# A change to a kernel

A Trainium2 kernel in raw Bass. Each change is traced through the code before it is run; then its result is given, and at the end why.

## The inputs

From the reference program:

~~~python
kernel_name = 'mk_metaformer_d4_conv_nchw256_r4_7f0809'
~~~

The reference program's inputs, by name, type and shape:

~~~text
x: float32 [8, 64, 32, 32]
L0_conv_w_qkv: float32 [768, 64]
L0_conv_w_out: float32 [64, 256]
L0_conv_b_out: float32 [64]
L0_ffn_Wg: float32 [64, 8]
L0_ffn_bg: float32 [8]
L0_ffn_W1: float32 [8, 64, 256]
L0_ffn_b1: float32 [8, 256]
L0_ffn_W2: float32 [8, 256, 64]
L0_ffn_b2: float32 [8, 64]
L1_conv_W: float32 [64, 64]
L1_conv_b: float32 [64]
L1_ffn_gate_w: float32 [64, 8]
L1_ffn_gate_b: float32 [8]
L1_ffn_W1: float32 [8, 64, 128]
L1_ffn_b1: float32 [8, 128]
L1_ffn_W2: float32 [8, 128, 64]
L1_ffn_b2: float32 [8, 64]
L2_conv_ln_w: float32 [64]
L2_conv_ln_b: float32 [64]
L2_conv_skip_scale: float32 [1]
L2_conv_proj_w: float32 [64, 64]
L2_conv_proj_b: float32 [64]
L2_conv_W_in: float32 [8, 66]
L2_conv_conv_w: float32 [48, 1, 3]
L2_conv_conv_b: float32 [48]
L2_conv_dt_bias: float32 [2]
L2_conv_A_log: float32 [2]
L2_conv_D: float32 [2]
L2_conv_rms_w: float32 [16]
L2_conv_W_out: float32 [16, 8]
L2_ffn_Wg: float32 [64, 8]
L2_ffn_bg: float32 [8]
L2_ffn_W1: float32 [8, 64, 256]
L2_ffn_b1: float32 [8, 256]
L2_ffn_W2: float32 [8, 256, 64]
L2_ffn_b2: float32 [8, 64]
L3_conv_w_reduce: float32 [64, 64]
L3_conv_w_span: float32 [9, 64]
L3_conv_gamma: float32 [64]
L3_conv_beta: float32 [64]
L3_ffn_Wr: float32 [64, 8]
L3_ffn_br: float32 [8]
L3_ffn_ln_g: float32 [8, 64]
L3_ffn_ln_b: float32 [8, 64]
L3_ffn_W1: float32 [8, 64, 256]
L3_ffn_b1: float32 [8, 256]
L3_ffn_W2: float32 [8, 256, 64]
L3_ffn_b2: float32 [8, 64]
~~~

## The kernel

This version passes the check below. Parts that the changes do not touch are left out, as marked.

~~~python
from contextlib import ExitStack
import numpy as np
import concourse.bass as bass
from concourse import mybir
FP32 = mybir.dt.float32
I32 = mybir.dt.int32
BF16 = mybir.dt.bfloat16
ALU = mybir.AluOpType
ACT = mybir.ActivationFunctionType
AX = mybir.AxisListType
B, C, S = 8, 64, 1024
R = 2
P = R * C
Q = B // R
T = 512
NT = Q * S // T
E = 8
TOK = 128
JS = S // TOK
EARLY = 2
GW = R * E
SPLIT, DM, DIN, DST, NH, HD = 8, 8, 16, 16, 2, 8
# ... lines 23 to 37 left out
LN_EPS = 1e-5
# ... lines 39 to 54 left out
    at, out = 0, {}
# ... lines 56 to 62 left out
        self.sem, self.base = sem, 0
    def at(self, n):
        return n + self.base
class Chain:
    def __init__(self, eng, count, start=0):
        self.eng, self.count, self.start, self.n = eng, count, start, 0
    def step(self, ins):
        self.n += 1
        ins.then_inc(self.count.sem, 1)
        self.eng.wait_ge(self.count.sem, self.count.at(self.start + self.n))
def build(nc, x_dram, w_dram, seg_dram, out_dram):
    ctx = ExitStack()
    with ctx:
# ... lines 76 to 78 left out
        def count(name):
            counts.append(Count(ctx.enter_context(nc.semaphore(name))))
            return counts[-1]
        X = sb("X", [P, Q * S])
        XN = sb("XN", [P, Q * S])
        W = sb("W", [P, NCOLS])
        ARENA = sb("ARENA", [P, ARENA_N])
# ... lines 86 to 90 left out
        end_dram = nc.dram_tensor("scratch_end", (P, NCH), FP32, kind="Internal").ap()
        gate_dram = nc.dram_tensor("scratch_g", (len(HIDDEN), NT, R, E, T), FP32, kind="Internal").ap()
        PS = ctx.enter_context(nc.psum_tensor("PS", [P, 8, T], FP32))
        def w(name, lo=0, hi=None, rows=slice(None)):
            at, n = COLS[name]
            return W[rows, at + lo:at + (n if hi is None else hi)]
        def apart(eng):
            eng.wait_ge(loaded.sem, CREDIT + 48)
        def half(r):
            return slice(r * C, (r + 1) * C)
# ... lines 101 to 105 left out
            def take(self, *shape):
                n = int(np.prod(shape))
                ap = self.room[:, self.used:self.used + n]
                self.used += n
                assert self.used <= self.room.shape[1], self.used
                if len(shape) == 2:
                    ap = ap.rearrange("p (a b) -> p a b", b=shape[1])
                if len(shape) == 3:
                    ap = ap.rearrange("p (a b c) -> p a b c", b=shape[1], c=shape[2])
                return ap
# ... lines 116 to 223 left out
        m_proj = count("m_proj")
        m_rate = count("m_rate")
        m_silu = count("m_silu")
        m_soft = count("m_soft")
        m_stored = [count(f"m_stored{k}") for k in range(4)]
        m_conv = count("m_conv")
        o_done = count("o_done")
        o_input = [count(f"o_input{k}") for k in range(2)]
        o_mean = count("o_mean")
        o_normed = count("o_normed")
        o_out = count("o_out")
        o_root = count("o_root")
        o_squared = count("o_squared")
        p_done = count("p_done")
        s_chain = count("s_chain")
# ... lines 239 to 250 stand in the diff
        s_unit = count("s_unit")
        with nc.Block() as block:
            @block.sync
            def _(sp):
                xv = x_dram.rearrange("(q r) c s -> (r c) q s", r=R)
                for r in range(R):
                    src = x_dram.rearrange("(q r) c s -> r c q s", r=R)[r]
                    sp.dma_start(X[half(r), :].rearrange("c (q s) -> c q s", q=Q), src).then_inc(loaded.sem, 16)
                sp.dma_start(W[:, 0:FIRST], w_dram[:, 0:FIRST]).then_inc(loaded.sem, 16)
                sp.dma_start(W[:, FIRST:], w_dram[:, FIRST:]).then_inc(loaded_rest.sem, 16)
                sp.wait_ge(loaded.sem, CREDIT + 48)
            @block.gpsimd
            def _(pool):
                for c in counts:
                    pool.sem_inc(c.sem, CREDIT)
# ... lines 266 to 268 left out
        def tile(buf, t):
            return buf[:, bass.ds(t * T, T)]
        def layer_norm(dst, src, eps, affine=None, gain=1.0):
            a = Arena()
            CB, VB = 5, 3
            LEAD = 2
            SB = 4
            SQ, LOG, INV, NRM = a.take(SB, T), a.take(VB, T), a.take(VB, T), a.take(VB, T)
# ... lines 277 to 283 left out
            with nc.Block() as block:
                @block.tensor
                def _(pe):
# ... lines 287 to 291 left out
                    def vary(t):
# ... lines 293 to 296 left out
                        nc.tensor.matmul(PS[:, CB + t % VB, :], w("mean64"), SQ[:, t % SB, :],
# ... lines 298 to 300 left out
                def _(act):
                    act.preload_act_table_set(LN_EXP)
                    def square(t):
                        if t % 2 == 0:
                            act.wait_ge(ln_centered.sem, ln_centered.at(t + 1))
                            if t >= SB:
                                act.wait_ge(ln_varied.sem, ln_varied.at(t - SB + 1))
                            nc.scalar.activation(SQ[:, t % SB, :], PS[:, t % CB, :], ACT.Square)\
                                .then_inc(ln_even.sem, 1)
                    def log(t):
# ... lines 311 to 313 left out
                        nc.scalar.activation(LOG[:, t % VB, :], PS[:, CB + t % VB, :], ACT.Ln, bias=w(eps), scale=gain)\
                            .then_inc(ln_log.sem, 1)
                    def exp(t):
# ... lines 317 to 319 left out
                        nc.scalar.activation(INV[:, t % VB, :], LOG[:, t % VB, :], ACT.Exp, scale=-0.5)\
# ... lines 321 to 324 left out
                    skewed(LEAD, square, invert)
                @block.vector
                def _(dve):
                    def square(t):
                        if t % 2:
                            dve.wait_ge(ln_centered.sem, ln_centered.at(t + 1))
                            nc.vector.tensor_copy(COPY[:, t // 2, :], PS[:, t % CB, :]).then_inc(ln_copied.sem, 1)
                            if t >= SB:
                                dve.wait_ge(ln_varied.sem, ln_varied.at(t - SB + 1))
                            dve.wait_ge(ln_copied.sem, ln_copied.at(t // 2 + 1))
                            nc.vector.tensor_tensor(SQ[:, t % SB, :], PS[:, t % CB, :], COPY[:, t // 2, :], ALU.mult)\
                                .then_inc(ln_odd.sem, 1)
                    def scale(t):
# ... lines 338 to 347 left out
                    skewed(LEAD, square, scale)
# ... lines 349 to 361 left out
        def layer_norm_twice(once, twice, src):
            a = Arena()
            FLY = 4
            SQ, LOG, INV, LOG2, INV2 = (a.take(FLY, T) for _ in range(5))
            assert a.used <= ROUTED.start
            with nc.Block() as block:
# ... lines 368 to 379 left out
                def _(act):
                    act.preload_act_table_set(LN_EXP)
                    with act.Fori(0, NT // FLY) as i:
# ... lines 383 to 386 left out
                        for k in range(FLY):
# ... lines 388 to 390 left out
                            nc.scalar.activation(LOG2[:, k, :], PS[:, FLY + k, :], ACT.Ln, bias=w("eps10"),
                                                 scale=1.0 + LN_EPS).then_inc(ln_log.sem, 1)
# ... lines 393 to 411 left out
        def experts(layer, over_all=False, norms=1, router=None):
# ... lines 413 to 416 left out
            G = T // TOK
            GR = G * R
            a = Arena()
            XS, H = a.take(2, T), a.take(4, R * T)
            XE = a.take(2, T) if renorm else XS
            PAIRED = not norms
# ... lines 423 to 428 left out
            SQ, CEN, VAR, INV, NEWT = (a.take(T) if norms else None for _ in range(5))
# ... lines 430 to 440 left out
            if renorm:
                pe_at = {0: "center", 1: "vary", 3.5: "logits", 4: "center2", 5: "vary2", 6.5: "turn"}
                act_at = {0: "square", 4: "bend square2", 6.5: "rows"}
                dve_at = {-1: "keep", 0: "start 3", 1: "3 3 norm", 3: "first second", 4: "keep2 weigh gate start2 3",
                          5: "3 3 norm2"}
            elif norms == 1:
                pe_at = {0: "center", 1: "vary", 4.5: "logits", 6.5: "turn"}
                act_at = {0: "square", 5: "bend", 6.5: "rows"}
                dve_at = {-1: "keep", 0: "start 3", 1: "3", 2: "3 norm", 4: "first second", 5: "weigh gate"}
            else:
                pe_at = {0: "logits"}, {0: "turn", 1: "turn"}
                act_at = {2: "bend"}, {0: "rows", 1: "rows"}
                dve_at = {1: "first", 2: "second", 4: "weigh", 6: "gate"}
                if blocks == 2:
                    pe_at = {0: "logits"}, {0: "turn", 2: "turn"}
                    act_at = {3: "bend"}, {0: "rows", 2: "rows"}
                    dve_at = {1: "first", 2: "second", 4: "weigh", 5: "gate"}
# ... lines 458 to 460 left out
            with nc.Block() as block:
                @block.sync
                def _(sp):
# ... lines 464 to 476 left out
                    def input_of(t):
                        if t > 1:
                            sp.wait_ge(e_hidden.sem, e_hidden.at((t - 1) * NB))
                        sp.dma_start(XS[:, t % 2, :], XN[:, t * T:(t + 1) * T]).then_inc(e_input[t % 2].sem, 16)
# ... lines 481 to 515 left out
                def _(pe):
# ... lines 517 to 524 left out
                    def vary(p, k, n):
                        pe.wait_ge(ln_squared.sem, ln_squared.at(p * NORMS + (n + 1)))
                        mm(PS[:, SIDE, :], w("mean64"), SQ, start=True, stop=True).then_inc(ln_varied.sem, 1)
# ... lines 528 to 550 left out
                    def prepare(what, p, k):
                        if what == "center":
                            center(p, k, 0)
                        elif what == "vary":
                            vary(p, k, 0)
                        elif what == "logits":
                            logits(p, k)
                        elif what == "center2":
                            center(p, k, 1)
                        elif what == "vary2":
                            vary(p, k, 1)
                        elif what == "turn":
                            transpose(p, 0)
                    def up(t, k, b, turn=None):
                        if norms and b == 0:
                            pe.wait_ge(ln_normed.sem, ln_normed.at((t + 1) * NORMS))
                        if not norms and b == 0 and turn is not None:
                            pe.wait_ge(e_input[k].sem, e_input[k].at((turn + 1) * 16))
# ... lines 569 to 623 left out
                def _(act):
                    f = nc.scalar.activation
                    act.preload_act_table(ACT.Gelu)
                    def square(p, n):
                        act.wait_ge(ln_taken.sem, ln_taken.at(p * (2 * NORMS) + (2 * n + 1)))
                        f(SQ, CEN, ACT.Square).then_inc(ln_squared.sem, 1)
                    def bend(p):
                        act.wait_ge(g_ranked.sem, g_ranked.at(p + 1))
                        if over_all:
                            f(EX, EX, ACT.Tanh, scale=0.5).then_inc(g_bent.sem, 1)
                        else:
                            f(D, D, ACT.Tanh, scale=0.5).then_inc(g_bent.sem, 1)
                    def rows(p, k, first):
# ... lines 637 to 640 left out
                    def prepare(steps, p, k, first=False):
                        for what in steps.split():
                            if what == "square":
                                square(p, 0)
                            elif what == "bend":
                                bend(p)
                            elif what == "square2":
                                square(p, 1)
                            elif what == "rows":
                                rows(p, k, first)
# ... lines 651 to 692 left out
                def _(dve):
# ... lines 694 to 761 left out
                    def prepare_all(p, k):
                        chains = [Chain(dve, ln_newton, p * (NORMS * NEWTON) + n * NEWTON) for n in range(NORMS)]
                        norm = [0]
# ... lines 765 to 781 left out
                    def tile_of(t, k, i, ahead=True):
                        prepare = prepare_all(i + 1 if PAIRED else t + 1, 1 - k)
# ... lines 784 to 799 left out
                        v.tensor_tensor(tile(X, t), tile(X, t), SUM[:, k, :], ALU.add).then_inc(e_fold.sem, 1)
                    prepare = prepare_all(0, 0)
# ... lines 802 to 829 left out
        def deep_experts(layer, norms=1, router=None):
# ... lines 831 to 834 left out
            G = T // TOK
            GR = G * R
            a = Arena()
            BAT, UPS, HS = 4, 3, 6
            XS, H = a.take(2, T), a.take(HS, R * T)
# ... lines 840 to 844 left out
            SQ, CEN = (a.take(T) if norms else None for _ in range(2))
            VAR, INV, NEWT = (a.take(GR) for _ in range(3))
# ... lines 847 to 855 left out
            if norms:
# ... lines 857 to 859 left out
                pe_at = {0: "center", 0.5: "logits", 2: "scale", 3: "turn"}
                act_at = {(0, 1): "square", (1, 1): "widen", (2, 1): "bend", (3, 1): "rows"}
                dve_at = {-1: "keep", 1: "invert", 3: "rank norm", 4: "weigh"}
            else:
# ... lines 864 to 866 left out
                pe_at = {1: "logits", 3: "turn"}
                act_at = {(1, 3): "bend", (3, 1): "rows"}
                dve_at = {1: "rank", 3: "weigh"}
# ... lines 870 to 874 left out
            with nc.Block() as block:
                @block.sync
                def _(sp):
# ... lines 878 to 890 left out
                    def input_of(t):
                        if t > 1:
                            sp.wait_ge(e_hidden.sem, e_hidden.at((t - 1) * NB))
                        sp.dma_start(XS[:, t % 2, :], XN[:, t * T:(t + 1) * T]).then_inc(e_input[t % 2].sem, 16)
# ... lines 895 to 918 left out
                def _(pe):
# ... lines 920 to 945 left out
                    def scale(p):
# ... lines 947 to 959 left out
                    def prepare(what, p):
                        if what == "center":
                            center(p)
                        elif what == "scale":
                            scale(p)
                        elif what == "logits":
                            logits(p)
                        elif what == "turn":
                            transpose(p)
# ... lines 969 to 1021 left out
                def _(act):
                    f = nc.scalar.activation
                    act.preload_act_table(ACT.Gelu)
                    def square(p):
                        act.wait_ge(ln_taken.sem, ln_taken.at(p * 2 + 1))
                        f(SQ, CEN, ACT.Square).then_inc(ln_squared.sem, 1)
# ... lines 1028 to 1031 left out
                    def bend(p):
                        act.wait_ge(g_ranked.sem, g_ranked.at(p + 1))
                        f(D, D, ACT.Tanh, scale=0.5).then_inc(g_bent.sem, 1)
                    def rows(p):
# ... lines 1036 to 1038 left out
                        nc.scalar.copy(RT[0:GW, p % 2, :], PS[0:GW, out_of("turn"), :]).then_inc(g_rows.sem, 1)
                    def prepare(what, p):
                        if what == "square":
                            square(p)
                        elif what == "widen":
                            widen(p)
                        elif what == "bend":
                            bend(p)
                        elif what == "rows":
                            rows(p)
# ... lines 1049 to 1069 left out
                def _(dve):
# ... lines 1071 to 1088 left out
                    def take(p):
                        dve.wait_ge(g_logits.sem, g_logits.at(p + 1))
                        Chain(dve, g_chain, p * (RANK + WEIGH)).step(
                            v.tensor_tensor(M, PS[:, out_of("logits"), 0:GR * E].rearrange("p (a e) -> p a e", e=E),
                                            over(INV), ALU.mult))
                        v.tensor_tensor(L, M, w(layer + "_bg").unsqueeze(1).to_broadcast([P, GR, E]), ALU.add)\
                            .then_inc(g_taken.sem, 1)
                    def norm(p, k):
                        dve.wait_ge(ln_scaled.sem, ln_scaled.at(p + 1))
                        v.tensor_tensor(XS[:, k, :], PS[:, out_of("scale"), :], CEN, ALU.mult)\
                            .then_inc(ln_normed.sem, 1)
# ... lines 1100 to 1147 left out
                    def tile_of(t, k, i, more=True):
                        prepare = prepare_all(t + 1, 1 - k)
# ... lines 1150 to 1165 left out
                        v.tensor_tensor(tile(X, t), tile(X, t), SUM[:, k, :], ALU.add).then_inc(e_fold.sem, 1)
                    prepare = prepare_all(0, 0)
# ... lines 1168 to 1193 left out
        def linear_attention():
            a = Arena()
            XIN, PC, PT, XT = a.take(2, S), a.take(2, S), a.take(R, JS, 2 * P), a.take(JS, R, C)
# ... lines 1197 to 1201 left out
            with nc.Block() as block:
                @block.sync
                def _(sp):
                    for k in range(2):
                        sp.dma_start(XIN[:, k, :], XN[:, k * S:(k + 1) * S]).then_inc(a_input[k].sem, 16)
# ... lines 1207 to 1213 left out
                def _(pe):
# ... lines 1215 to 1222 left out
                    def pair(q, k, i, more=True):
                        XS = XIN[:, k, :]
                        def turn(u):
# ... lines 1226 to 1244 left out
                        for j in range(JS):
                            for r in range(R):
                                last = mm(PS[half(r), 6, 0:2 * P], XT[:, j, r, :], PT[:, r, j, :],
                                          start=j == 0, stop=j == JS - 1)
# ... lines 1249 to 1253 left out
                        for r in range(R):
                            for b in range(2):
                                u = r * 2 + b
                                last = mm(PS[:, 7 - 2 * r, b * P:(b + 1) * P], w("l0_wvT", b * P, (b + 1) * P, half(r)),
                                          GT[half(r), b * P:(b + 1) * P], start=True, stop=True)
# ... lines 1259 to 1267 left out
                        for b in range(2):
                            for r in range(R):
                                last = mm(PS[half(r), 7, 0:C], w("l0_wq", b * C, (b + 1) * C), B1S[:, r * 2 + b, :],
# ... lines 1271 to 1274 left out
                        for h in range(2):
                            for r in range(R):
                                last = mm(PS[half(r), 4 + h, :], MT[half(r), :], XS[half(r), h * T:(h + 1) * T],
# ... lines 1278 to 1282 left out
                    with pe.Fori(0, Q // 2 - 1) as i:
                        for k in range(2):
                            pair(i * 2 + k, k, i)
                    pair(Q - 2, 0, Q // 2 - 1)
                    pair(Q - 1, 1, Q // 2 - 1, more=False)
                @block.scalar
                def _(act):
                    act.preload_act_table_set(LN_EXP)
                    with act.Fori(0, Q) as q:
                        for u in range(NU):
# ... lines 1293 to 1296 left out
                            nc.scalar.activation(PC[:, u % 2, :], wide(2 * (u % 2)), ACT.Exp,
# ... lines 1298 to 1304 left out
                def _(dve):
                    v = nc.vector
                    def pair(q, more=True):
                        def maximum(u, q=q):
                            dve.wait_ge(a_k.sem, a_k.at(q * NU + (u + 1)))
                            v.tensor_reduce(NM[:, u:u + 1], wide(2 * (u % 2)), AX.X, ALU.max, negate=True)\
# ... lines 1311 to 1325 left out
                        for r in range(R):
                            v.tensor_tensor(CT[:, 2 * r:2 * r + 2, :],
                                            PS[:, 7 - 2 * r, 0:2 * P].rearrange("p (b d) -> p b d", b=2),
                                            w("heads").unsqueeze(1).to_broadcast([P, 2, P]), ALU.mult)\
# ... lines 1330 to 1332 left out
                        v.tensor_tensor(B1S, PS[:, 6, 0:NU * C].rearrange("p (b c) -> p b c", b=NU),
                                        SUM.unsqueeze(2).to_broadcast([P, NU, C]), ALU.mult)\
# ... lines 1335 to 1340 left out
                            maximum(1, q + 1)
                        for h in range(2):
                            dve.wait_ge(a_out.sem, a_out.at(q * 2 + (h + 1)))
                            xt = X[:, bass.ds(q * S + h * T, T)]
                            v.scalar_tensor_tensor(xt, PS[:, 4 + h, :], w("l0_bo"), xt, ALU.add, ALU.add)\
                                .then_inc(a_done.sem, 1)
                    for u in range(2):
                        dve.wait_ge(a_k.sem, a_k.at(u + 1))
                        v.tensor_reduce(NM[:, u:u + 1], wide(2 * u), AX.X, ALU.max, negate=True)\
                            .then_inc(a_maxed.sem, 1)
                    with dve.Fori(0, Q - 1) as q:
                        pair(q)
                    pair(Q - 1, more=False)
        def similarity():
            a = Arena()
# ... lines 1356 to 1483 stand in the diff
        ENDS = ARENA[:, ARENA_N - B * NH * NCH:].rearrange("p (b h j) -> p b h j", b=B, h=NH)
        IDLE_ROOM = Arena(W[:, IDLE])
        MOVE = IDLE_ROOM.take(UNITS4 * S).bitcast(BF16).rearrange("p (u s) -> p u s", u=UNITS4)
        FIXED = IDLE_ROOM.take(S).bitcast(BF16)
        LOADS = PARTS * (1 + SQ4) * 16
        QUADS = [slice(g * CHUNK, (g + 1) * CHUNK) for g in range(SQ4)]
        def load_constants(sp):
            for k in range(2):
                sp.dma_start(MOVE[0:SEG_DYN, :, k * S:(k + 1) * S],
                             seg_dram[0:SEG_DYN, 0:UNITS4 * S].rearrange("r (u s) -> r u s", u=UNITS4))\
                    .then_inc(c_const.sem, 16)
                for rows in (slice(0, SEG_AT), slice(SEG_DYN, SEG_K)):
                    sp.dma_start(FIXED[rows, k * S:(k + 1) * S], seg_dram[rows, UNITS4 * S:])\
                        .then_inc(c_const.sem, 16)
        def load_ends(sp, quads=range(SQ4)):
            for g in quads:
                for s2 in range(2):
                    rows = end_dram[QUADS[g], :].rearrange("(b s h) j -> s b h j", b=B, h=NH)[s2]
                    lo = g * CHUNK + s2 * DST
                    sp.dma_start(ENDS[lo:lo + DST, :, :, :], rows.unsqueeze(0).to_broadcast([DST, B, NH, NCH]))\
                        .then_inc(c_ends.sem, 16)
        def load_xbc(sp, b):
            k = b % 2
            for n, done in enumerate((c_in_x[k], c_in_b[k], c_in_c[k])):
# ... lines 1508 to 1510 left out
        def load_growth(sp, b):
            for g in range(SQ4):
                lo = g * CHUNK + b * UNITS4
                src = eac_dram[lo:lo + UNITS4, :].unsqueeze(1).to_broadcast([UNITS4, HD, S])
                sp.dma_start(XBC[b % 2][QUADS[g], 3, :], src).then_inc(c_in_e[b % 2].sem, 16)
        def load_segments(sp, b, parts=range(PARTS)):
# ... lines 1517 to 1533 left out
        def mamba_project():
# ... lines 1535 to 1547 left out
            with nc.Block() as block:
                @block.sync
                def _(sp):
                    load_constants(sp)
                    for q in range(Q):
                        for u, k in enumerate(KINDS):
# ... lines 1554 to 1579 left out
                    for k in range(4):
                        sp.wait_ge(m_stored[k].sem, m_stored[k].at(Q * NU // 4 * 16))
# ... lines 1582 to 1587 left out
                def _(pe):
                    mm = nc.tensor.matmul
                    for q in range(Q):
# ... lines 1591 to 1613 left out
                def _(act):
# ... lines 1615 to 1624 left out
                    f(EAC, ACC_DT, ACT.Exp).then_inc(m_bent.sem, 1)
                    act.wait_ge(m_acc.sem, m_acc.at(5))
                    f(TAIL, TAIL, ACT.Exp).then_inc(m_bent.sem, 1)
# ... lines 1628 to 1684 left out
        def mamba_scan():
# ... lines 1686 to 1690 left out
            BS, CS, XS, YD = (a.take(2, P) for _ in range(4))
# ... lines 1692 to 1710 left out
            with nc.Block() as block:
# ... lines 1712 to 1731 left out
                def _(pool):
                    def early(t):
# ... lines 1734 to 1741 left out
                        nc.gpsimd.tensor_tensor(pieces(XS[:, t % 2, :]), pieces(XT[:, n, :]),
                                                DDT[:, n * SQ4:(n + 1) * SQ4, b, :].unsqueeze(3)
                                                .to_broadcast([P, SQ4, UNITS4, HD]), ALU.mult).then_inc(c_xs.sem, 1)
                    def weigh(t):
# ... lines 1746 to 1749 left out
                        nc.gpsimd.tensor_tensor(places[:, :, :, 0:HD], pieces(XT[:, n, :]),
                                                DTT[:, n * SQ4:(n + 1) * SQ4, b, :].unsqueeze(3)
                                                .to_broadcast([P, SQ4, UNITS4, HD]), ALU.mult).then_inc(c_xd.sem, 1)
# ... lines 1753 to 1766 left out
                    def spread(b):
                        if b > 1:
                            pool.wait_ge(c_carried.sem, c_carried.at((b - 1) * NB))
                        for h in range(NH):
                            out = DECAY[:, b % 2, :].rearrange("p (n h q) j -> p h n q j", h=NH, q=HD)[:, h]
                            nc.gpsimd.tensor_copy(out[:, :, :, 1:],
                                                  ENDS[:, b, h, :].rearrange("p (n j) -> p n j", j=SQ4).unsqueeze(2)
                                                  .to_broadcast([P, NB, HD, SQ4])).then_inc(c_decay.sem, 1)
# ... lines 1775 to 1804 left out
                def _(act):
# ... lines 1806 to 1819 left out
                    def bend(t):
# ... lines 1821 to 1823 left out
                        f(L[:, t % 2, :], PS[:, SEG + t % 2, :], ACT.Exp).then_inc(c_exp.sem, 1)
                    def take(t):
                        act.wait_ge(c_states.sem, c_states.at(t + 1))
                        if t > 1:
                            act.wait_ge(c_carried.sem, c_carried.at(t - 1))
                        state = PS[:, OWN + t % 2, 0:P].rearrange("p (j s c) -> p s c j", s=2, c=DIN)
                        f(cells(GAIN[:, t % 2, :])[:, :, 1:], state[:, 0], ACT.Copy, scale=w("m_own", 0, 1))\
                            .then_inc(c_half.sem, 1)
# ... lines 1832 to 1840 left out
                def _(dve):
                    v = nc.vector
                    def turn(t):
# ... lines 1844 to 1876 left out
                    def keep(t):
# ... lines 1878 to 1881 left out
                        v.tensor_tensor(M[:, k, :].rearrange("p (s h t) -> p s h t", s=2, h=NH),
                                        L[:, k, :].rearrange("p (s h t) -> p s h t", s=2, h=NH),
                                        PS[:, GRAM + k, 0:2 * P].rearrange("p (s t) -> p s t", s=2)
                                        .unsqueeze(2).to_broadcast([P, 2, NH, P]), ALU.mult).then_inc(c_kept.sem, 1)
# ... lines 1886 to 1912 left out
                def _(pe):
# ... lines 1914 to 1934 left out
                    def mix(k):
                        for j, t in enumerate(SLOTS):
                            for u in range(UNITS4):
                                for g in QUADS:
                                    last = mm(PS[g, MIXED + k, P + j * CHUNK:P + (j + 1) * CHUNK],
                                              XD[g, k, j, u * CHUNK:(u + 1) * CHUNK],
                                              M[g, k, u * P + j * CHUNK:u * P + (j + 1) * CHUNK],
                                              start=u == 0, stop=u == UNITS4 - 1)
                        last.then_inc(c_mixed.sem, 1)
# ... lines 1944 to 1964 left out
        def mamba_gate():
            a = Arena()
            G, SQ = a.take(2, R, S), a.take(2, R, S)
            ROOT, YN = a.take(2, S), a.take(2, S)
            WO = a.take(C)
            def both(bank):
                return PS[:, bank:bank + 2, :].rearrange("p a b -> p (a b)")
            with nc.Block() as block:
# ... lines 1973 to 2009 left out
                def _(act):
                    f = nc.scalar.activation
                    act.preload_act_table_set(LN_EXP)
                    def square(q):
                        k = q % 2
                        act.wait_ge(o_input[k].sem, o_input[k].at((q // 2 + 1) * (R * 16)))
                        if q > 1:
                            act.wait_ge(o_mean.sem, o_mean.at(q - 1))
                        for r in range(R):
                            f(SQ[:, k, r, :], G[:, k, r, :], ACT.Square).then_inc(o_squared.sem, 1)
                    def root(q):
                        k = q % 2
                        act.wait_ge(o_mean.sem, o_mean.at(q + 1))
                        if q > 1:
                            act.wait_ge(o_normed.sem, o_normed.at(q - 1))
                        step = Chain(act, o_root, q * 2).step
                        step(f(ROOT[:, k, :], both(4 * k), ACT.Ln, bias=w("eps5")))
                        step(f(ROOT[:, k, :], ROOT[:, k, :], ACT.Exp, scale=-0.5))
# ... lines 2028 to 2033 left out
                def _(dve):
                    v = nc.vector
                    v.tensor_scalar(WO, w("m_wout"), w("m_rms"), None, ALU.mult).then_inc(o_gain.sem, 1)
                    for q in range(Q):
# ... lines 2038 to 2040 left out
                        v.tensor_tensor(YN[:, k, :], both(4 * k + 2), ROOT[:, k, :], ALU.mult).then_inc(o_normed.sem, 1)
                        dve.wait_ge(o_normed.sem, o_normed.at(q + 1))
                        xt = XN[:, q * S:(q + 1) * S]
                        v.scalar_tensor_tensor(xt, xt, w("m_skip"), YN[:, k, :], ALU.mult, ALU.add)\
                            .then_inc(o_done.sem, 1)
        def mamba_output():
            FLY = 4
# ... lines 2048 to 2064 left out
        def involution():
            a = Arena()
            RR, RN = a.take(Q * S), a.take(Q * S)
            XP = a.take(2, PAD * PAD).rearrange("p k (a b) -> p k a b", b=PAD)
            TMP, SUM, OSUM, OTMP = a.take(5, T), a.take(2, T), a.take(T), a.take(T)
            TOTAL, NEGM, SS, SD, SCALE, SHIFT, VAR = (a.take(1) for _ in range(7))
            ROWS_T = T // IMG
            with nc.Block() as block:
                @block.tensor
                def _(pe):
# ... lines 2075 to 2078 left out
                    for src, done in ((TOTAL, 1), (SS, 2)):
                        pe.wait_ge(b_total.sem, b_total.at(done))
                        mm(PS[:, 0, 0:1], w("pairs"), src, start=True, stop=True).then_inc(b_moment.sem, 1)
                @block.scalar
                def _(act):
# ... lines 2084 to 2088 left out
                    f(RN, RR, ACT.Square, bias=NEGM, accum_out=SS).then_inc(b_total.sem, 1)
# ... lines 2090 to 2092 left out
                    f(RN, RR, ACT.Relu, bias=SHIFT, scale=SCALE).then_inc(b_total.sem, 1)
# ... lines 2094 to 2113 left out
            with nc.Block() as block:
# ... lines 2115 to 2137 left out
                def _(dve):
                    v = nc.vector
                    with dve.Fori(0, Q // 2) as i:
                        for k in range(2):
                            q = i * 2 + k
                            dve.wait_ge(i_input[k].sem, i_input[k].at((i + 1) * 16))
                            for h in range(2):
                                xt = X[:, bass.ds(q * S + h * T, T)]
# ... lines 2146 to 2208 left out
def packed(inputs):
# ... lines 2210 to 2212 left out
    def put(name, a, rows=slice(None)):
        at, n = COLS[name]
# ... lines 2215 to 2230 left out
    def both(a):
        return _np.concatenate([a] * R)
# ... lines 2233 to 2244 left out
    put("l1_b", _np.tile(f["L1_conv_b"], (P, 1)))
# ... lines 2246 to 2317 left out
~~~

## The check

Each version is built for the chip and then run in the instruction-level simulator with its race detector on. The run must end, and the outputs must be finite and agree with the reference within bounds. A version can fail by a data race, a semaphore race, a deadlock, NaN or inf, wrong values, a read of memory that it has not written, or a refusal by the build. The simulator fills memory that was never written with NaN and refuses most reads of bytes that still belong to an earlier tile. The race detector takes semaphore waits and drains, with what follows from them, as order. Queue order serves between TensorE's matmuls and transposes, except in the row-tile case below; on another engine it does not order a compute instruction's write after an earlier compute instruction's read, whatever the distance. It also counts as data races, when nothing orders them, two engines on one PSUM bank and 32-partition quadrant, reads included; two matmuls from different row tiles of one tiling mode into one bank and quadrant; and two Pool instructions in which different Q7 cores both read or both write the same 16 partitions, the cores being counted from each operand's start partition. A wait on an engine's compute instruction covers its earlier compute instructions. Most reads of SBUF or PSUM bytes last written under another tensor's name are refused, padding included.

## Change 1, to the kernel above

~~~diff
--- before.py
+++ after.py
@@ -239,12 +239,13 @@
         p_out = count("p_out")
         s_done = count("s_done")
         s_input = [count(f"s_input{k}") for k in range(2)]
-        s_mixed = count("s_mixed")
+        s_mixed = [count(f"s_mixed{r}") for r in range(R)]
+        s_clip = count("s_clip")
         s_norm = count("s_norm")
-        s_power = count("s_power")
+        s_power = [count(f"s_power{r}") for r in range(R)]
         s_relu = count("s_relu")
         s_root = count("s_root")
-        s_sim = count("s_sim")
+        s_sim = [count(f"s_sim{r}") for r in range(R)]
         s_squared = count("s_squared")
         s_t = count("s_t")
         s_tcopy = count("s_tcopy")
@@ -1356,128 +1357,154 @@
             XS, XH = a.take(2, S), a.take(2, S)
             SQ, RN = a.take(S), a.take(S)
             TT = [a.take(R, JS, C) for _ in range(2)]
-            RL, R2 = a.take(R, S), a.take(R, S)
-            NB = JS * R
+            RL, R2 = (a.take(R * 2, S).rearrange("p (r k) s -> p r k s", r=R) for _ in range(2))
             def both(bank):
                 return PS[:, bank:bank + 2, :].rearrange("p a b -> p (a b)")
-            pe_at = {1: "mapped", 3: "norm"}
-            act_at = {1: "square", 5: "root"}
-            dve_at = {2: "shift", 4: "guard", 6: "unit"}
-            def pairs(eng, body, prepare, steps):
-                for at in sorted(steps):
-                    prepare(steps[at], 0, 0, 0)
-                with eng.Fori(0, Q // 2 - 1) as i:
-                    for k in range(2):
-                        body(i * 2 + k, k, lambda at, i=i, k=k:
-                             at in steps and prepare(steps[at], i * 2 + (k + 1), 1 - k, i + k))
-                body(Q - 2, 0, lambda at: at in steps and prepare(steps[at], Q - 1, 1, Q // 2 - 1))
-                body(Q - 1, 1, lambda at: None)
             with nc.Block() as block:
                 @block.sync
                 def _(sp):
-                    for k in range(2):
-                        sp.dma_start(XS[:, k, :], XN[:, k * S:(k + 1) * S]).then_inc(s_input[k].sem, 16)
-                    with sp.Fori(0, Q // 2 - 1) as i:
-                        for k in range(2):
-                            sp.wait_ge(s_unit.sem, s_unit.at(i * 2 + (k + 1)))
-                            sp.dma_start(XS[:, k, :], XN[:, bass.ds(i * (2 * S) + (k + 2) * S, S)])\
-                                .then_inc(s_input[k].sem, 16)
+                    for q in range(Q):
+                        if q > 1:
+                            sp.wait_ge(s_unit.sem, s_unit.at(q - 1))
+                        sp.dma_start(XS[:, q % 2, :], XN[:, q * S:(q + 1) * S]).then_inc(s_input[q % 2].sem, 16)
                 @block.tensor
                 def _(pe):
                     mm = nc.tensor.matmul
-                    def prepare(what, q, k, turn):
-                        if what == "mapped":
-                            pe.wait_ge(s_input[k].sem, s_input[k].at((turn + 1) * 16))
-                            pe.wait_ge(s_chain.sem, s_chain.at(q))
-                            for r in range(R):
-                                for m in range(JS):
-                                    last = mm(PS[:, 4 + r, m * C:(m + 1) * C],
-                                              XS[half(r), k, m * TOK:(m + 1) * TOK],
-                                              w("l1_wT", rows=half(r)), start=True, stop=True)
-                            last.then_inc(s_t.sem, 1)
-                        else:
-                            pe.wait_ge(s_squared.sem, s_squared.at(q + 1))
+                    def mapped(q):
+                        k = q % 2
+                        pe.wait_ge(s_input[k].sem, s_input[k].at((q // 2 + 1) * 16))
+                        pe.wait_ge(s_chain.sem, s_chain.at(max(q, 1)))
+                        for r in range(R):
+                            for m in range(JS):
+                                last = mm(PS[:, 4 + r, m * C:(m + 1) * C],
+                                          XS[half(r), k, m * TOK:(m + 1) * TOK],
+                                          w("l1_wT", rows=half(r)), start=True, stop=True)
+                        last.then_inc(s_t.sem, 1)
+                    def norm(q):
+                        pe.wait_ge(s_squared.sem, s_squared.at(q + 1))
+                        if q:
                             pe.wait_ge(s_tcopy.sem, s_tcopy.at((q + 1) * R))
+                        for h in range(2):
+                            last = mm(PS[:, 4 + h, :], w("ones64"), SQ[:, h * T:(h + 1) * T],
+                                      start=True, stop=True)
+                        last.then_inc(s_norm.sem, 1)
+                    def similar(q, m):
+                        k, n = q % 2, q * JS + m
+                        if m == 0:
+                            pe.wait_ge(s_unit.sem, s_unit.at(q + 1))
+                        for r, read in enumerate((s_relu, s_clip)):
+                            if n:
+                                pe.wait_ge(read.sem, read.at(n))
                             for h in range(2):
-                                last = mm(PS[:, 4 + h, :], w("ones64"), SQ[:, h * T:(h + 1) * T],
-                                          start=True, stop=True)
-                            last.then_inc(s_norm.sem, 1)
-                    def body(q, k, beside):
-                        pe.wait_ge(s_unit.sem, s_unit.at(q + 1))
-                        def similar(m):
-                            for r in range(R):
-                                pe.wait_ge(s_relu.sem, s_relu.at(q * NB + (m * R + r - 1)))
-                                for h in range(2):
-                                    last = mm(PS[:, 2 * r + h, :], XH[half(r), k, m * TOK:(m + 1) * TOK],
-                                              XH[half(r), k, h * T:(h + 1) * T], start=True, stop=True)
-                                last.then_inc(s_sim.sem, 1)
-                        def mix(m):
-                            if m == 0:
-                                pe.wait_ge(s_done.sem, s_done.at(q * 2))
-                            for r in range(R):
-                                pe.wait_ge(s_power.sem, s_power.at(q * NB + (m * R + r + 1)))
-                                for h in range(2):
-                                    last = mm(PS[half(r), 6 + h, :], TT[k][:, r, m, :],
-                                              R2[:, r, h * T:(h + 1) * T], start=m == 0, stop=m == JS - 1)
-                                last.then_inc(s_mixed.sem, 1)
-                        similar(0)
-                        for m in range(1, JS):
-                            similar(m)
-                            mix(m - 1)
-                            beside(m)
-                        mix(JS - 1)
-                    pairs(pe, body, prepare, pe_at)
+                                last = mm(PS[:, 2 * r + h, :], XH[half(r), k, m * TOK:(m + 1) * TOK],
+                                          XH[half(r), k, h * T:(h + 1) * T], start=True, stop=True)
+                            last.then_inc(s_sim[r].sem, 1)
+                    def mix(q, m):
+                        n = q * JS + m
+                        if q and m == 0:
+                            pe.wait_ge(s_done.sem, s_done.at(q * 2))
+                        for r in range(R):
+                            pe.wait_ge(s_power[r].sem, s_power[r].at(n + 1))
+                            for h in range(2):
+                                last = mm(PS[half(r), 6 + h, :], TT[q % 2][:, r, m, :],
+                                          R2[:, r, n % 2, h * T:(h + 1) * T], start=m == 0, stop=m == JS - 1)
+                            last.then_inc(s_mixed[r].sem, 1)
+                    norm(0)
+                    mapped(0)
+                    similar(0, 0)
+                    for q in range(Q):
+                        for m in range(JS):
+                            if m + 1 < JS:
+                                similar(q, m + 1)
+                            elif q + 1 < Q:
+                                similar(q + 1, 0)
+                            if q == 0 and m == 0:
+                                pe.wait_ge(s_tcopy.sem, s_tcopy.at(R))
+                            mix(q, m)
+                            if q + 1 < Q and m == 0:
+                                mapped(q + 1)
+                            if q + 1 < Q and m == 2:
+                                norm(q + 1)
                 @block.scalar
                 def _(act):
                     act.preload_act_table_set(LN_EXP)
-                    def prepare(what, q, k, turn):
-                        if what == "square":
-                            act.wait_ge(s_input[k].sem, s_input[k].at((turn + 1) * 16))
+                    def square(q):
+                        k = q % 2
+                        act.wait_ge(s_input[k].sem, s_input[k].at((q // 2 + 1) * 16))
+                        if q:
                             act.wait_ge(s_unit.sem, s_unit.at(q))
-                            nc.scalar.activation(SQ, XS[:, k, :], ACT.Square).then_inc(s_squared.sem, 1)
-                        else:
-                            step = Chain(act, s_root, q * 2).step
-                            act.wait_ge(s_chain.sem, s_chain.at(q + 1))
-                            step(nc.scalar.activation(SQ, RN, ACT.Ln, scale=1.0 / C))
-                            step(nc.scalar.activation(SQ, SQ, ACT.Exp, scale=-0.5))
-                    def body(q, k, beside):
+                        nc.scalar.activation(SQ, XS[:, k, :], ACT.Square).then_inc(s_squared.sem, 1)
+                    def root(q):
+                        step = Chain(act, s_root, q * 2).step
+                        act.wait_ge(s_chain.sem, s_chain.at(q + 1))
+                        step(nc.scalar.activation(SQ, RN, ACT.Ln, scale=1.0 / C))
+                        step(nc.scalar.activation(SQ, SQ, ACT.Exp, scale=-0.5))
+                    def power(n):
+                        act.wait_ge(s_sim[0].sem, s_sim[0].at(n + 1))
+                        if n > 1:
+                            act.wait_ge(s_power[0].sem, s_power[0].at(n - 1))
+                        nc.scalar.activation(RL[:, 0, n % 2, :], both(0), ACT.Relu).then_inc(s_relu.sem, 1)
+                        act.wait_ge(s_relu.sem, s_relu.at(n + 1))
+                        if n > 1:
+                            act.wait_ge(s_mixed[0].sem, s_mixed[0].at(n - 1))
+                        nc.scalar.activation(R2[:, 0, n % 2, :], RL[:, 0, n % 2, :], ACT.Square)\
+                            .then_inc(s_power[0].sem, 1)
+                    square(0)
+                    root(0)
+                    for q in range(Q):
                         for m in range(JS):
-                            for r in range(R):
-                                act.wait_ge(s_sim.sem, s_sim.at(q * NB + (m * R + r + 1)))
-                                act.wait_ge(s_power.sem, s_power.at(q * NB + (m * R + r - 1)))
-                                nc.scalar.activation(RL[:, r, :], both(2 * r), ACT.Relu).then_inc(s_relu.sem, 1)
-                            beside(m)
-                    pairs(act, body, prepare, act_at)
+                            power(q * JS + m)
+                            if q + 1 < Q and m == 1:
+                                square(q + 1)
+                            if q + 1 < Q and m == 4:
+                                root(q + 1)
                 @block.vector
                 def _(dve):
                     v = nc.vector
-                    def prepare(what, q, k, turn):
-                        if what == "shift":
-                            dve.wait_ge(s_t.sem, s_t.at(q + 1))
-                            for r in range(R):
-                                v.tensor_tensor(TT[k][:, r, :, :], PS[:, 4 + r, :].rearrange("p (m c) -> p m c", c=C),
-                                                w("l1_b").unsqueeze(1).to_broadcast([P, JS, C]), ALU.add)\
-                                    .then_inc(s_tcopy.sem, 1)
-                        elif what == "guard":
-                            dve.wait_ge(s_norm.sem, s_norm.at(q + 1))
-                            v.tensor_scalar(RN, both(4), 1e-16, None, ALU.max).then_inc(s_chain.sem, 1)
-                        else:
-                            dve.wait_ge(s_root.sem, s_root.at((q + 1) * 2))
-                            v.scalar_tensor_tensor(XH[:, k, :], XS[:, k, :], C ** -0.5, SQ, ALU.mult, ALU.mult)\
-                                .then_inc(s_unit.sem, 1)
-                    def body(q, k, beside):
+                    def shift(q):
+                        dve.wait_ge(s_t.sem, s_t.at(q + 1))
+                        for r in range(R):
+                            v.tensor_tensor(TT[q % 2][:, r, :, :], PS[:, 4 + r, :].rearrange("p (m c) -> p m c", c=C),
+                                            w("l1_b").unsqueeze(1).to_broadcast([P, JS, C]), ALU.add)\
+                                .then_inc(s_tcopy.sem, 1)
+                    def guard(q):
+                        dve.wait_ge(s_norm.sem, s_norm.at(q + 1))
+                        v.tensor_scalar(RN, both(4), 1e-16, None, ALU.max).then_inc(s_chain.sem, 1)
+                    def unit(q):
+                        dve.wait_ge(s_root.sem, s_root.at((q + 1) * 2))
+                        v.scalar_tensor_tensor(XH[:, q % 2, :], XS[:, q % 2, :], C ** -0.5, SQ, ALU.mult, ALU.mult)\
+                            .then_inc(s_unit.sem, 1)
+                    def power(n):
+                        dve.wait_ge(s_sim[1].sem, s_sim[1].at(n + 1))
+                        if n > 1:
+                            dve.wait_ge(s_power[1].sem, s_power[1].at(n - 1))
+                        v.tensor_scalar(RL[:, 1, n % 2, :], both(2), 0.0, None, ALU.max).then_inc(s_clip.sem, 1)
+                        dve.wait_ge(s_clip.sem, s_clip.at(n + 1))
+                        if n > 1:
+                            dve.wait_ge(s_mixed[1].sem, s_mixed[1].at(n - 1))
+                        v.tensor_tensor(R2[:, 1, n % 2, :], RL[:, 1, n % 2, :], RL[:, 1, n % 2, :], ALU.mult)\
+                            .then_inc(s_power[1].sem, 1)
+                    def add(q):
+                        for r in range(R):
+                            dve.wait_ge(s_mixed[r].sem, s_mixed[r].at((q + 1) * JS))
+                        for h in range(2):
+                            xt = tile(X, q * 2 + h)
+                            v.tensor_tensor(xt, PS[:, 6 + h, :], xt, ALU.add).then_inc(s_done.sem, 1)
+                    guard(0)
+                    unit(0)
+                    shift(0)
+                    for q in range(Q):
                         for m in range(JS):
-                            for r in range(R):
-                                dve.wait_ge(s_relu.sem, s_relu.at(q * NB + (m * R + r + 1)))
-                                dve.wait_ge(s_mixed.sem, s_mixed.at(q * NB + (m * R + r - 1)))
-                                v.tensor_tensor(R2[:, r, :], RL[:, r, :], RL[:, r, :], ALU.mult)\
-                                    .then_inc(s_power.sem, 1)
-                            beside(m)
-                        dve.wait_ge(s_mixed.sem, s_mixed.at(q * NB + NB))
-                        for h in range(2):
-                            xt = X[:, bass.ds(q * S + h * T, T)]
-                            v.tensor_tensor(xt, PS[:, 6 + h, :], xt, ALU.add).then_inc(s_done.sem, 1)
-                    pairs(dve, body, prepare, dve_at)
+                            power(q * JS + m)
+                            if q and m == 0:
+                                add(q - 1)
+                            if q + 1 < Q and m == 2:
+                                shift(q + 1)
+                            if q + 1 < Q and m == 3:
+                                guard(q + 1)
+                            if q + 1 < Q and m == 5:
+                                unit(q + 1)
+                    add(Q - 1)
         SCAN_AT = ARENA_N - 2 * 5 * S - B * NH * NCH
         XBC = [ARENA[:, at:at + 5 * S].rearrange("p (k s) -> p k s", k=5)
                for at in (SCAN_AT + 5 * S, SCAN_AT)]
~~~

### Trace

1. The diff, hunk by hunk.
   - Semaphores: `s_mixed`, `s_power` and `s_sim` become one per half `r`; `s_clip` is new.
   - Buffers: `RL` and `R2` grow from `[R, S]` to `[R, 2, S]`, with a slot `n % 2`. `NB`, the step tables and `pairs` go.
   - Sync: the `XS` loads are unrolled over q; q > 1 waits on `s_unit.at(q - 1)`.
   - PE: `mapped` and `norm` (banks 4 and 5), `similar` (banks 0 to 3) and `mix` (banks 6 and 7) are unrolled. The prologue is `norm(0)`, `mapped(0)`, `similar(0, 0)`.
   - ACT: `square`, `root`, and `power` for half 0 (Relu then Square).
   - DVE: `shift`, `guard`, `unit`, `power` for half 1, and `add`. The prologue is `guard(0)`, `unit(0)`, `shift(0)`.

2. Semaphores and space. Four more semaphores are made. The total count is in left-out lines, so no limit can be tested. The arena now takes XS and XH 4096, SQ and RN 2048, TT 2048, RL and R2 8192: 16384 floats against 12288 before. `involution` takes 8192 for RR and RN, 2560 + 1024 + 512 + 512 for its sums, 7 single columns and XP of unprinted size. `ARENA_N` is left out, so no overflow can be shown. `take(R * 2, S)` gives a 2-D view of 4 by 1024, and the added `rearrange` splits 4 into r = 2 and k = 2. The shapes agree.

3. `RL` and `R2` slots. At n = 0 and 1 there is no wait and the slots are fresh. At n = 2, slot 0 of `RL` is rewritten after `s_power[0].at(1)`, the completion of the Square of n = 0 which read it. `R2` slot 0 is rewritten after `s_mixed[0].at(1)`, which `mix` of n = 0 raises. At n = 31 the values are 30 and 30. The Relu-to-Square read is covered by `s_relu.at(n + 1)`. Half 1 is the same with `s_clip`, `s_power[1]` and `s_mixed[1]`. `tensor_scalar` reads one PSUM input, `both(2)`, and writes SBUF, which is legal.

4. Banks 0 to 3. `similar` for n = 5 waits for `s_relu.at(5)` before banks 0 and 1, and `s_clip.at(5)` before banks 2 and 3. Both readers of n = 4 have finished. Row tile 0 writes banks 0 and 1, row tile 1 writes 2 and 3, so no bank takes two row tiles. ACT reads only 0 and 1 and DVE only 2 and 3. Closed.

5. Banks 6 and 7. `mix` at m = 0 of q = 1 waits for `s_done.at(2)`, after both adds of q = 0. The halves write different quadrants with K = 128, so `start` of one half clears only its own quadrants, as the Trainium skill's PSUM page has it. `add` waits on both `s_mixed[r].at((q + 1) * 8)`. For q = 3 that is 32, and `mix(3, 7)` brings it to 32. Closed.

6. Banks 4 and 5.
   - `norm(0)` writes, `guard(0)` reads and raises `s_chain` to 1, and `mapped(0)` waits on `s_chain.at(max(0, 1))`, which is 1.
   - `shift(0)` reads, then PE waits on `s_tcopy.at(2)` before `mix(0, 0)` and hence before `mapped(1)`.
   - `norm(1)` waits on `s_tcopy.at(4)`, raised by `shift(1)`.
   - `mapped(2)` waits on `s_chain.at(2)`, raised by `guard(1)`.
   All bank reuse is ordered.

7. `SQ`, `RN`, `XH`, `TT`. `square(1)` waits on `s_unit.at(1)`, the last reader of `SQ`. `root` follows `guard`, which follows the PE read of `SQ`. `guard(1)` rewrites `RN` after DVE has waited on `s_root.at(2)` in `unit(0)`. `shift(2)` writes `TT[0]` at q = 1, m = 2, after `add(0)` has waited for both `s_mixed` at 8, so `mix(0, *)` is finished. `unit(2)` writes `XH[:, 0, :]` at q = 1, m = 5, after the same wait; `similar(0, 7)` precedes `mix(0, 7)` on PE. Closed.

8. Deadlock. The prologue: `square(0)`, `norm(0)`, `guard(0)`, then `root(0)` and `mapped(0)`, then `unit(0)`, then `shift(0)`. No cycle. In the middle, at q = 1: `norm(2)` comes after `mix(1, 2)` on PE, needing `s_tcopy` 6 from DVE at m = 2, which needs `mapped(2)` issued after `mix(1, 0)`. DVE at m = 3 needs `s_sim[1]` for n = 11, issued before `mix(1, 2)`. `unit(2)` at m = 5 needs `root(2)` at ACT m = 4, after `guard(2)`. `similar(2, 0)` is issued at m = 7. Everything advances.

9. `XS` reuse. Load q = 2 writes `XS[:, 0, :]` after `sp.wait_ge(s_unit.sem, s_unit.at(q - 1))`, that is value 1, the completion of `unit(0)`. The readers of slot 0 for q = 0 are `square(0)` on ACT, `mapped(0)` on PE and `unit(0)` on DVE. Does `s_unit` at 1 cover `mapped(0)`?
   - `unit(0)` waits on `s_root.at(2)`; `root(0)` waits on `s_chain.at(1)`; `guard(0)` waits on `s_norm.at(1)`; `norm(0)` waits on `s_squared.at(1)`.
   - On PE `norm(0)` comes before `mapped(0)`, so the wait on `s_norm` covers nothing of `mapped(0)`.
   - `mapped(0)` raises `s_t`, and the first wait on it is in `shift(0)`, which DVE runs after `unit(0)`.
   - `mapped(0)` itself waits only on `s_input[0]` at 16 and `s_chain` at 1, so from `guard(0)` onward it runs beside `root(0)` and `unit(0)`.
   So no chain leads from the matmul reads of `XS[half(r), 0, ...]` to the load of q = 2. The sync engine has no other wait in the loop.

10. Is the order restored elsewhere? The removed code prepared `1: "mapped"` before `3: "norm"` on PE, so `s_norm` covered `mapped` and `s_unit` covered it in turn. The new loop keeps that order for q + 1 (`mapped` at m = 0, `norm` at m = 2), so load 3 after `s_unit.at(2)` is covered for `mapped(1)`. Only the prologue turns it round. Load 2 is therefore unordered against `mapped(0)`. In time the matmuls would usually end while two 1024-wide activations and the DVE operation run, so values may well be right, but the detector takes only waits as order.

11. Could it count as a semaphore race on `s_input[0]` first? `mapped(0)` waits for 16 there, and load 2's increments are likewise not ordered after that wait. Load 0 has already brought the count to 16 before `square(0)`, hence before `norm(0)` finishes, so the later increments cannot be what meets this wait. The memory conflict is the plainer fault.

12. Weighing. The slots, banks, counts and progress close. The unordered access is the `XS[:, 0, :]` read by `mapped(0)` against the DMA write for q = 2, present on every schedule as a missing edge. The forecast is a data race; the unseen `ARENA_N` leaves a smaller possibility of a build refusal.

Verdict before the run: it fails with a data race (chance of passing: 6 in 100).

### Result

The version failed with a data race.

~~~text
RaceCondition: Single-core race (core 0)
WRITE(ARENA) without proper synchronization with prior op READ(ARENA) which is PE instruction #1003, but this WRITE is only synchronized with PE instructions through #1002. The current op is SDMA packets on HWDGE queue of SP (qSPDynamicHW) engines 0,1,2,3,4,5,6,7,8,9,10,11,12,13,14,15 (#50 on engine 0).
Prior Instruction I-3434 :  PE Matmult wait:S[s_chain]>=5 out=[dt.float32@PS_set+2048:[[4096, 128], [1, 64]]] in=[dt.float32@W_set+1613:[[16356, 64], [1, 64]], dt.float32@ARENA_set:[[23600, 64], [1, 128]]] start_tensor_calc=True stop_tensor_calc=True tile_size=(64, 128) tile_position=(0, 0) 
Current Instruction I-3424 :  SP DMACopy wait:S[s_unit]>=5 out=[dt.float32@ARENA_set:[[23600, 128], [1, 1024]]] in=[dt.float32@XN_set+2048:[[4096, 128], [1, 1024]]] queue=qSPDynamicHW mode=Copy oob_is_err=True cce_op=AluOpType.bypass single_packet=False ant_dge_precooked=False  update:S[s_input0]+=16
~~~

## Trying a fix

Step 9 found this. PE #1003 is `mapped(0)`'s first matmul, waiting for `s_chain` >= 5; the write, load 2 behind `s_unit` >= 5, covers PE only through #1002, `norm(0)`. The load needs an edge from `mapped(q - 2)`; `s_t` supplies it without disturbing the prologue's bank order.

~~~diff
--- before.py
+++ after.py
@@ -1367,4 +1367,5 @@
                         if q > 1:
                             sp.wait_ge(s_unit.sem, s_unit.at(q - 1))
+                            sp.wait_ge(s_t.sem, s_t.at(q - 1))
                         sp.dma_start(XS[:, q % 2, :], XN[:, q * S:(q + 1) * S]).then_inc(s_input[q % 2].sem, 16)
                 @block.tensor
~~~

`mapped(q - 2)` raises `s_t` to q - 1 after its last matmul, so loads 2 and 3 now follow every PE read of their slot, while `s_unit` still covers ACT and DVE. The increments of load 2 also follow `mapped(0)`'s wait on `s_input[0]`. Neither `mapped(0)` nor `mapped(1)` needs a later load, so no cycle arises. No space or count changes. A hidden second race is the remaining risk, but the other reuses appear ordered. Chance of passing: 91 in 100.

The patched version passed the check.

The pass confirms that load 2 lacked only an edge from `mapped(0)`; the patched version was not run on a chip. The added wait cures the fault. At q = 3 it repeats order that `s_unit` already brings through `norm(1)`. Load 2 gives up its overlap with `mapped(0)`; the change's slots and split are kept. Another place is the prologue, with `mapped(0)` before `norm(0)` and `shift(0)` before `guard(0)`, which no run tested. The swap alone would deadlock, because `mapped(0)` waits for `s_chain`, which `guard(0)` raises only after `norm(0)`. `mapped(0)` would have to drop that wait, and `norm(0)` would have to wait for `s_tcopy.at(R)` before it overwrites banks 4 and 5.

## Why change 1 failed

By the check's rule, a wait on an engine's compute instruction covers that instruction and its earlier compute instructions, not one issued after it. Before the change, "mapped" at step 1 preceded "norm" at step 3 on PE, so the order of issue carried the `XS` reads into the refill's wait. On a chip nothing else enforces the order either, and the Trainium skill's architecture overview calls unsynchronised access to the same memory a real hazard.

The trace in hindsight. Steps 9 and 10 decided it. One wording in step 10 is false: it says "the detector takes only waits as order", but the check also takes drains, and queue order between TensorE's matmuls and transposes, except in the row-tile case. No drain is printed on this path, so the finding stands.

Step 2 left `ARENA_N` and the semaphore limit open. The message prints an ARENA row of 23600 floats, and the build went through, so both doubts are settled. Step 11 was right to put the memory conflict first. Its semaphore doubt falls even without the patch: load 2's increments are ordered after load 0's, which `square(0)` waited for, and an increment ordered after those that a `wait_ge` counted is safe.

To carry over. When a change issues a reader of a reused buffer after an instruction that it used to precede on its engine, in a prologue or elsewhere, trace the waits before the buffer's next write back to each reader: a semaphore from the earlier instruction does not by itself cover one now issued after it.
